# A change to a kernel

A Trainium2 kernel in raw Bass. Each change is traced through the code before it is run; then its result is given, and at the end why.

## The inputs

From the reference program:

~~~python
kernel_name = 'mk_adaln_attn_ffn_d2_seqx_r8_f1a274'
~~~

The reference program's inputs, by name, type and shape:

~~~text
x: float32 [4, 256, 256]
fside_BxSxS_0: float32 [4, 256, 256]
cond_512: float32 [4, 64]
L0_cond_w: float32 [256]
L0_cond_u: float32 [256]
L0_attn_Wq: float32 [256, 256]
L0_attn_Wk: float32 [256, 256]
L0_attn_Wv: float32 [256, 256]
L0_attn_Wo: float32 [256, 256]
L0_cond2_w: float32 [256]
L0_cond2_u: float32 [256]
L0_ffn_w1: float32 [1024, 256]
L0_ffn_g1: float32 [256]
L0_ffn_w2: float32 [1024, 256]
L0_ffn_g2: float32 [256]
L0_ffn_w3: float32 [256, 1024]
L0_ffn_g3: float32 [1024]
L1_cond_w: float32 [256]
L1_cond_u: float32 [256]
L1_attn_in_proj_w: float32 [1344, 256]
L1_attn_conv_w: float32 [768, 4]
L1_attn_conv_b: float32 [768]
L1_attn_dt_bias: float32 [64]
L1_attn_A_log: float32 [64]
L1_attn_D: float32 [64]
L1_attn_norm_w: float32 [512]
L1_attn_out_proj_w: float32 [256, 512]
L1_cond2_w: float32 [256]
L1_cond2_u: float32 [256]
L1_ffn_w_gate: float32 [8, 256]
L1_ffn_w1: float32 [8, 704, 256]
L1_ffn_w2: float32 [8, 256, 704]
L1_ffn_w3: float32 [8, 704, 256]
~~~

## The kernel

This version passes the check below. Parts that the changes do not touch are left out, as marked.

~~~python
import concourse.bass as bass
from concourse import mybir
from contextlib import ExitStack
from math import exp
P = 128
B, T, D = 4, 256, 256
N = B * T
CT = D // P
NT = N // P
HALF = 512
NCH = N // HALF
NH, HD = 16, 16
# ... lines 13 to 20 left out
HG = SH // 4
PROJ = DIN + DIN + 2 * NS + SH
NE, FF = 8, 704
BLK = N * 2 // P + NE - 1
# ... lines 25 to 35 stand in the diff
    FR = mybir.dt.float32r
    ALU = mybir.AluOpType
    ACT = mybir.ActivationFunctionType
    X = mybir.AxisListType.X
    with ExitStack() as ctx:
        def sb(name, shape, dt=F):
            return ctx.enter_context(nc.sbuf_tensor(name, shape, dt))
        def sem(name):
            return ctx.enter_context(nc.semaphore(name))
        ARENA = 30 * 1024
        arena_at = (nc.sbuf_base + 31) // 32 * 32
        arena = sb("arena", [P, ARENA])
# ... lines 48 to 53 left out
        R = sb("R", [P, 4, NCH, CT * HALF])
        ident = sb("ident", [P, P])
        identb = sb("identb", [P, P], BF)
        ones = sb("ones", [P, P])
        negmask = sb("negmask", [P, P], BF)
# ... lines 59 to 65 left out
        iota = sb("iota", [P, NE])
# ... lines 67 to 153 left out
        st = [arena[:, 29 * K + 512 * i:29 * K + 512 * (i + 1)] for i in range(2)]
        anegb = sb("anegb", [P, SH])
        anegj = sb("anegj", [P, HG])
        def placed(name, words, shape, dt):
# ... lines 158 to 184 stand in the diff
        top = sb("top", [P, NT, NE])
        tix = sb("tix", [P, NT, NE], U32)
# ... lines 187 to 205 stand in the diff
            return PS[:, i, 0:n]
# ... lines 207 to 227 stand in the diff
            def done(ins, name=own):
                count[name] = count.get(name, 0) + 1
                ins.then_inc(S[name], 1)
                eng.wait_ge(S[name], count[name])
# ... lines 232 to 234 left out
        def _(sp):
            def load(dst, src, group):
                sp.dma_start(dst, src).then_inc(ld[group], 16)
# ... lines 238 to 245 left out
            for n, m in (("ident", ident), ("negmask", negmaskf), ("ugt", ugt), ("tri", tri),
                         ("step", step), ("iota", iota)):
                load(m[:], a[n], "const")
            load(wqkvo, a["wqkvo"], "attn")
            load(hmask[:], a["hmask"], "attn")
# ... lines 251 to 288 stand in the diff
            def gate_add(i, k):
                c = i % 2
                g, nf, nb, df, db = sums[i == 1]
# ... lines 292 to 306 left out
            pool.wait_ge(ld["attn"], 32)
            pool.wait_ge(S["act_q"], 4)
            def masked(u):
                i, g = divmod(u, 4)
                if u >= QRING:
                    pool.wait_ge(S["pe_sc"], u - QRING + 1)
# ... lines 313 to 332 left out
            pool.wait_ge(S["dve_scale"], 1)
            pool.wait_ge(S["pool_z2"], 2)
            for c in range(2):
                pool.tensor_tensor(zs[c][1], zz[c][1], per_token(iscale[:, 1, :], c, D), ALU.mult).then_inc(S["pool_zs"], 1)
            for i in range(NT):
                pool.wait_ge(S["dve_h"], 2 * i + 2)
                pool.tensor_tensor(z3[:, i, :], hh[i % 2], gb[:, 2 * D:2 * D + H], ALU.mult).then_inc(S["pool_z3"], 1)
            def steps(i):
                if i >= 1:
                    pool.wait_ge(S["pe_seg"], 2 * i)
                pool.tensor_tensor(stp, dAj[:, i, :, :].unsqueeze(3).broadcast_to([P, NC, HG, Q]),
                                   step[:].unsqueeze(1).unsqueeze(1).broadcast_to([P, NC, HG, Q]),
                                   ALU.mult).then_inc(S["pool_stp"], 1)
                if i >= 1:
                    pool.wait_ge(S["pe_e"], i)
                pool.tensor_copy(dAe.rearrange("p (h j q) -> p h j q", h=HG, j=4),
                                 dA[:, i, :].rearrange("p (j h) -> p h j", j=4).unsqueeze(3).broadcast_to([P, HG, 4, SP_]))\
                    .then_inc(S["pool_dae"], 1)
            pool.wait_ge(S["dve_A"], 6)
            pool.memset(xbd[0].rearrange("p c h j q -> p (c h j q)"), 0.0).then_inc(S["pool_zero"], 1)
            pool.wait_ge(S["dve_dt"], 2)
            pool.wait_ge(S["dve_ddt"], 1)
            steps(0)
            pool.wait_ge(S["pe_dt"], 1)
            pool.wait_ge(S["pe_gate"], 8)
            pool.wait_ge(S["pe_xbc"], 6)
            pool.memset(xbd[1].rearrange("p c h j q -> p (c h j q)"), 0.0).then_inc(S["pool_zero"], 1)
            pool.memset(xbd[2].rearrange("p c h j q -> p (c h j q)"), 0.0).then_inc(S["pool_zero"], 1)
            steps(1)
            for i in range(NT):
                pool.wait_ge(S["act_seg"], 2 * i + 2)
                pool.wait_ge(S["dve_gm"], i + 1)
                pool.tensor_tensor(lm[i % MRING], lm[i % MRING], gm.unsqueeze(2).broadcast_to([P, NC, HG, Q]), ALU.mult)\
# ... lines 366 to 387 stand in the diff
            sc = nc.scalar
            LN_EXP = "natural_log_exp_and_others"
            sc.preload_act_table(ACT.Sigmoid)
            act.wait_ge(S["pe_cond"], 1)
            sc.activation(tf[:], bank(7, B), ACT.Sigmoid).then_inc(S["act_cond"], 1)
            sc.preload_act_table_set(LN_EXP)
            act.wait_ge(ld["small"], 64)
            done(sc.activation(ew[:], wu[:, :, 0, :], ACT.Exp))
            sc.activation(ew[:], ew[:], ACT.Exp, scale=-1.0).then_inc(S["act_exw"], 1)
            for ct in range(CT):
                act.wait_ge(S["dve_fmin"], ct + 1)
                sc.activation(ek[:, ct, :], ek[:, ct, :], ACT.Exp).then_inc(S["act_ek"], 1)
# ... lines 400 to 407 left out
            def reciprocal_guess(i):
# ... lines 409 to 411 left out
                sc.activation(db, db, ACT.Exp, scale=-1.0).then_inc(S["act_guess"], 1)
            bonus(0)
            bonus(1)
            act.wait_ge(ld["ffn"], 48)
# ... lines 416 to 419 left out
            def sigmoid_x(m, c):
                act.wait_ge(ld["x"], 16)
                if m:
                    act.wait_ge(S["dve_x"], [0, 4, X_ATT + 4, X_FFN + 2][m] + c * [0, 4, 4, 2][m])
                sc.activation(A[:, :, c * HALF:(c + 1) * HALF], xT[:, :, c * HALF:(c + 1) * HALF], ACT.Sigmoid)\
                    .then_inc(S["act_sg"], 1)
# ... lines 426 to 435 left out
            for i in range(4):
                act.wait_ge(S["pe_q"], i + 1)
                sc.activation(qT[:, i % 2, (i // 2) * HALF:(i // 2 + 1) * HALF], bank(i % 2), ACT.Copy,
                              scale=HD ** -0.5).then_inc(S["act_q"], 1)
# ... lines 440 to 542 left out
            def conv_start(k):
                act.wait_ge(S["pe_xbc"], k + 1)
                n = XBC_BANK[k]
                done(sc.activation(xc[:, k, :], PSB[:, n * HALF:(n + 2) * HALF], ACT.Identity,
                                   scale=convw[:, k, 3:4], bias=convb[:, k:k + 1]), "act_cv")
# ... lines 548 to 553 left out
            for k in range(6):
# ... lines 555 to 559 left out
                act.wait_ge(S["dve_cv"], k + 1)
                sc.activation(xc[:, k, :], xc[:, k, :], ACT.Silu).then_inc(S["act_xc"], 1)
            def squares(i):
                act.wait_ge(S["dve_hg"], i + 1)
                tok = slice(i * P, (i + 1) * P)
                sc.activation(xc[:, 0:XT, tok], ya[:, :, tok], ACT.Square).then_inc(S["act_hg2"], 1)
            for i in range(NT):
                if i >= MRING:
                    act.wait_ge(S["pe_yd"], i - MRING + 1)
                for h in range(2):
                    act.wait_ge(S["pe_seg"], 2 * i + h + 1)
                    sc.activation(lm[i % MRING].rearrange("p c h t -> p (c h t)")[:, h * K:(h + 1) * K], PSB[:, 0:2 * HALF],
                                  ACT.Exp).then_inc(S["act_seg"], 1)
                act.wait_ge(S["pe_e"], i + 1)
                if i >= 2:
                    act.wait_ge(S["dve_yo"], i - 1)
                sc.activation(es[i % 2], bank(2), ACT.Exp).then_inc(S["act_e"], 1)
                act.wait_ge(S["pe_tok"], i + 1)
                tok = slice(i * P, (i + 1) * P)
                for k in range(XT):
                    sc.activation(xc[:, k, tok], xc[:, k, tok], ACT.Copy, scale=dskip[:, k:k + 1]).then_inc(S["act_skip"], 1)
# ... lines 581 to 584 left out
            def root_of_half(c):
                act.wait_ge(S["dve_v2"], c + 1)
                sc.activation(rsb, rsb, ACT.Sqrt).then_inc(S["act_sq2"], 1)
# ... lines 588 to 633 stand in the diff
            v = nc.vector
            dve.wait_ge(ld["f"], 16)
            for ct in range(CT):
                done(v.tensor_scalar(ek[:, ct, :], fT[:, ct, :], 30.0, None, ALU.min), "dve_fmin")
# ... lines 638 to 644 left out
            dve.wait_ge(ld["small"], 64)
# ... lines 646 to 653 left out
            def gate_step(i, k):
# ... lines 655 to 658 left out
                if k == 0:
                    four = [P, CT, B // NCH, T]
# ... lines 661 to 682 left out
            def gate(m, c):
                dve.wait_ge(S["act_sg"], 2 * m + c + 1)
                a_ = A[:, :, c * HALF:(c + 1) * HALF]
                done(v.tensor_tensor(a_, a_, R[:, m, c, :].rearrange("p (a n) -> p a n", a=CT), ALU.mult), "dve_A")
# ... lines 687 to 694 left out
                done(v.tensor_tensor(wtmp[:], wtmp[:], wsc[:], ALU.mult), "dve_ln")
            def keys_values(c):
                for mt in range(CT):
                    dve.wait_ge(S["pe_k"], CT * c + mt + 1)
                    done(v.tensor_copy(kT[:, mt, c * HALF:(c + 1) * HALF], bank(2 + mt)), "dve_k")
                for i in range(4 * c, 4 * c + 4):
                    dve.wait_ge(S["pe_v"], i + 1)
                    done(v.tensor_copy(vv[:, i, :, 0:HD], bank(4 + i % 4, D).rearrange("p (h d) -> p h d", h=NH)), "dve_v")
# ... lines 703 to 720 left out
            def ternary(w):
                dve.wait_ge(S["act_tanh"], w + 1)
                done(v.tensor_scalar(wter[:, w, :], R[:, 1 + w].rearrange("p c n -> p (c n)"), MAGIC, MAGIC,
                                     ALU.add, ALU.subtract), "dve_tern")
            done(v.memset(vv[:, :, :, HD:VW], 1.0))
# ... lines 726 to 733 stand in the diff
                sl = xT[:, :, i * P:(i + 1) * P]
                done(v.tensor_tensor(sl, sl, PS[:, 7, 256:512].rearrange("p (a n) -> p a n", a=CT), ALU.add), "dve_x")
            def normalise(i):
                dve.wait_ge(S["pe_z"], 4 * (i + 1))
                zp = PS[:, 6, 0:NH * VW].rearrange("p (h d) -> p h d", h=NH)
                done(v.reciprocal(rinv[:, i % 2, :], zp[:, :, HD]))
                if i >= 2:
                    dve.wait_ge(S["pe_zt"], i - 1)
                done(v.tensor_tensor(zn[i % 2].rearrange("p (h d) -> p h d", h=NH), zp[:, :, 0:HD],
                                     rinv[:, i % 2, :].unsqueeze(2).broadcast_to([P, NH, HD]), ALU.mult), "dve_zn")
            for u in range(32):
# ... lines 745 to 747 left out
                dve.wait_ge(S["pe_sc"], u + 1)
                if u >= 2:
                    dve.wait_ge(S["act_exp"], 4 * (u - 1))
                src = PSB[:, 2 * (u % 2) * HALF:(2 * (u % 2) + 2) * HALF].rearrange("p (j s) -> p j s", j=4)
                done(v.tensor_reduce(nmx[:, u % 2, :], src[:, :, 0:P * (tt + 1)], X, ALU.max, negate=True), "dve_max")
# ... lines 753 to 780 left out
            done(v.tensor_scalar(msq[:], ss[:], 1.0 / D, 1e-8, ALU.mult, ALU.add), "dve_var")
# ... lines 782 to 791 left out
            done(v.scalar_tensor_tensor(iscale[:], ipeak[:], 127.0, r1, ALU.mult, ALU.mult), "dve_scale")
# ... lines 793 to 803 left out
                done(v.tensor_tensor(sl, sl, PS[:, 5, 0:256].rearrange("p (a n) -> p a n", a=2), ALU.add), "dve_x")
# ... lines 805 to 820 left out
                    done(v.tensor_scalar(msq3[:, t], ss3[:, t], 1.0 / H, 1e-8, ALU.mult, ALU.add), "dve_var3")
# ... lines 822 to 827 left out
                    done(v.scalar_tensor_tensor(iscale3[:, t], iscale3[:, t], 127.0, rms3[:, t], ALU.mult, ALU.mult), "dve_scale3")
# ... lines 829 to 848 left out
            done(v.tensor_tensor(dA, dt, anegb[:].unsqueeze(1).broadcast_to([P, NT, SH]), ALU.mult), "dve_dt")
# ... lines 850 to 859 left out
                    done(v.tensor_tensor(ddt, dt, t1.rearrange("p (i h) -> p i h", i=NT), ALU.mult), "dve_ddt")
# ... lines 861 to 877 left out
                    done(v.tensor_tensor(hjp(xdd[i % 2]), hjp(xt), nat(ddt[:, i, :]), ALU.mult), "dve_tok")
# ... lines 879 to 898 left out
                done(v.tensor_tensor(st[n], st[n], bank(7), ALU.add), "dve_s")
            def mean_of_half(c):
                dve.wait_ge(S["pe_var"], c + 1)
                done(v.tensor_scalar(rsb, bank(c), 1.0 / DIN, 1e-5, ALU.mult, ALU.add), "dve_v2")
# ... lines 903 to 905 left out
            def gated(i):
                yt = ya[:, :, i * P:(i + 1) * P]
                dve.wait_ge(S["pe_yd"], i + 1)
                done(v.tensor_tensor(yt, yo[i % 2].rearrange("p (a n) -> p a n", a=XT),
                                     bank(6).rearrange("p (a n) -> p a n", a=XT), ALU.add), "dve_y")
                dve.wait_ge(S["act_skip"], 4 * (i + 1))
                done(v.tensor_tensor(yt, yt, xc[:, 0:XT, i * P:(i + 1) * P], ALU.add))
                done(v.tensor_tensor(yt, yt, sg[:, :, i * P:(i + 1) * P], ALU.mult), "dve_hg")
# ... lines 914 to 916 left out
            for i in range(NT):
                for c in range(NC):
                    state(i, c)
                    if i % 2 and c == NC - 1 and i + 1 < NT:
                        dve.wait_ge(S["pe_yo"], 4 * i + 3)
# ... lines 922 to 926 left out
                dve.wait_ge(S["pe_yo"], 4 * (i + 1))
                dve.wait_ge(S["act_e"], i + 1)
                done(v.tensor_tensor(yo[i % 2], es[i % 2], bank(3), ALU.mult), "dve_yo")
# ... lines 930 to 933 left out
            def finish(ch):
                for mt in range(CT):
                    k = 2 * ch + mt
                    dve.wait_ge(S["pe_op"], k + 1)
# ... lines 938 to 1016 stand in the diff
            def acc(dst, pairs, name=None):
                for n, (l, r) in enumerate(pairs):
                    last = mm(dst, l, r, start=(n == 0), stop=(n == len(pairs) - 1))
                if name:
                    last.then_inc(S[name], 1)
                return last
            pe.wait_ge(ld["small"], 64)
# ... lines 1024 to 1026 left out
            pe.wait_ge(ld["attn"], 32)
            pe.wait_ge(ld["const"], 6 * 16)
            for ch in range(NCH):
                pe.wait_ge(S["dve_A"], ch + 1)
                for mt in range(CT):
                    for qk in range(2):
                        if ch:
                            pe.wait_ge(S["act_q" if qk == 0 else "dve_k"], mt + 1)
# ... lines 1035 to 1038 left out
                for i in range(4 * ch, 4 * ch + 4):
                    if ch:
                        pe.wait_ge(S["dve_v"], i - 3)
                    acc(bank(4 + i % 4, D), [(A[:, kt, i * P:(i + 1) * P], wqkvo[:, 2, kt, :]) for kt in range(CT)], "pe_v")
            def scores(u):
# ... lines 1044 to 1046 left out
                if u >= 2:
                    pe.wait_ge(S["act_exp"], 4 * (u - 1))
# ... lines 1049 to 1270 left out
            for i in range(NT):
                for c in range(NC):
# ... lines 1273 to 1276 left out
                    pe.wait_ge(S["dve_tok"], i + 1)
                    pe.wait_ge(S["dve_s"], 8 * (i // 2) + 4 * (i % 2) + c + 1)
                    if i and c == 0:
                        pe.wait_ge(S["dve_yo"], i)
# ... lines 1281 to 1286 left out
                    last.then_inc(S["pe_yo"], 1)
# ... lines 1288 to 1300 left out
            def logits(c):
                pe.wait_ge(S["dve_A"], 7 + c)
                for i in range(4 * c, 4 * c + 4):
                    acc(PS[:, c, (i % 4) * NE:(i % 4 + 1) * NE], [(A[:, kt, i * P:(i + 1) * P], wgate[:, kt, :]) for kt in range(CT)], "pe_lg")
            def token_rows(c):
                for i in range(4):
# ... lines 1307 to 1325 stand in the diff
                        n = (6 - 4 * c) * HALF + i * D + ct * P
                        last = nc.tensor.transpose(PSB[:, n:n + P], xT[:, ct, (4 * c + i) * P:(4 * c + i + 1) * P], ident[:])
                last.then_inc(S["pe_xtok"], 1)
# ... lines 1329 to 1342 stand in the diff
                    pe.wait_ge(S["act_xbt"], b)
                else:
                    pe.wait_ge(S["act_xtok"], 1)
                for k in range(CT):
                    last = nc.tensor.transpose(PS[:, 6, k * P:(k + 1) * P], xin[:, b % RING, k * P:(k + 1) * P], ident[:])
                last.then_inc(S["pe_xbt"], 1)
            def up_block(b):
                w, u = ring[:, b % RING, :], 3 * (b % 2)
                pe.wait_ge(ld_ring[b % RING], 16 * (b // RING + 1))
                pe.wait_ge(S["act_xbt"], b + 1)
                if b >= 2:
                    pe.wait_ge(S["dve_hb"], b - 1)
                def tile(dst, t):
# ... lines 1356 to 1371 stand in the diff
                    pe.wait_ge(S["act_xtok"], 1)
                h = hb[b % 2]
                last = acc(bank(7, D), [(h[:, f * P:(f + 1) * P], w[:, f, :]) for f in range(5)]
                           + [(h[0:64, 640:768], w[0:64, 5, :])])
                last.then_inc(S["pe_y"], 1)
            turn_block(0)
            pe.wait_ge(S["act_xtok"], 2)
# ... lines 1379 to 1392 left out
def arrange(x):
    import numpy as np
    f4 = np.float32
# ... lines 1396 to 1399 left out
    def rows(v):
        return np.ascontiguousarray(np.broadcast_to(v, (P,) + v.shape))
# ... lines 1402 to 1425 left out
    def up(w):
        return w.transpose(0, 2, 1).reshape(NE, CT, P, FF)
    w1, w3 = up(x["L1_ffn_w1"]), up(x["L1_ffn_w3"])
    full = FF // P * P
    both = np.concatenate([w1[..., :full], w3[..., :full], w1[..., full:], w3[..., full:]], 3)
    dn = np.zeros((NE, FT * P, D), f4)
# ... lines 1432 to 1444 stand in the diff
    o["negmask"] = np.where(r[None, :] > r[:, None], -3.3e38, 0.0).astype(f4)
    same = (r[:, None] // Q) == (r[None, :] // Q)
    o["ugt"] = (same & (r[:, None] > r[None, :])).astype(f4)
    o["tri"] = (same & (r[:, None] <= r[None, :])).astype(f4)
    o["cones"] = np.ascontiguousarray(np.broadcast_to(((r[:, None] // Q) == np.arange(NC)[None, :])[:, :, None], (P, NC, P))).astype(f4)
    o["step"] = ((r[:, None] % Q) <= np.arange(Q)[None, :]).astype(f4)
    o["notfirst"] = rows((np.arange(T) > 0).astype(f4))
    o["hmask"] = ((r[:, None] // HD) == np.arange(8)[None, :]).astype(f4)
    o["iota"] = rows(np.arange(NE, dtype=f4))
    return {k: np.ascontiguousarray(v) for k, v in o.items()}
# ... lines 1455 to 1463 stand in the diff
    from concourse.bass_utils import run_bass_kernel_spmd
    arrays = arrange({k: np.asarray(v) for k, v in inputs.items()})
    nc = bacc.Bacc("TRN2", target_bir_lowering=False, num_devices=1)
# ... lines 1467 to 1470 stand in the diff
~~~

## The check

Each version is built for the chip and then run in the instruction-level simulator with its race detector on. The run must end, and the outputs must be finite and agree with the reference within bounds. A version can fail by a data race, a semaphore race, a deadlock, NaN or inf, wrong values, a read of memory that it has not written, or a refusal by the build. The simulator fills memory that was never written with NaN and refuses most reads of bytes that still belong to an earlier tile.

## Change 1, to the kernel above

~~~diff
--- before.py
+++ after.py
@@ -25,11 +25,12 @@
 FT = 6
 UPW = 11 * P
 EW = CT * UPW + FT * D
-ROW = D + 4
 RING = 4
+YB = 4
+OUT = 2 * N
 E30 = exp(30.0)
 MAGIC = 1.5 * 2.0 ** 23
-def build(nc, a, slots, out):
+def build(nc, a, arow, ypair, out):
     F = mybir.dt.float32
     BF = mybir.dt.bfloat16
     U32 = mybir.dt.uint32
@@ -158,27 +159,30 @@
             return nc.alloc_sbuf_tensor_at(name, shape, dt, offset=arena_at + 4 * words)
         ring = arena[:, 0:RING * EW].rearrange("p (r n) -> p r n", r=RING)
         o = RING * EW
-        rows = arena[:, o:o + NT * ROW].rearrange("p (i n) -> p i n", i=NT)
-        o += NT * ROW
+        rows = arena[:, o:o + NT * D].rearrange("p (i n) -> p i n", i=NT)
+        o += NT * D
         xtok = arena[:, o:o + NT * D].rearrange("p (i n) -> p i n", i=NT)
         o += NT * D
         assert o <= 24 * K + 512
         o = 25 * K
-        xin = arena[:, o:o + RING * ROW].rearrange("p (r n) -> p r n", r=RING)
-        o += RING * ROW
+        xin = arena[:, o:o + RING * D].rearrange("p (r n) -> p r n", r=RING)
+        o += RING * D
         xbT = [arena[:, o + 256 * i:o + 256 * (i + 1)].rearrange("p (k n) -> p k n", k=CT) for i in range(2)]
         o += 512
         sl = [arena[:, o + 768 * i:o + 768 * (i + 1)] for i in range(2)]
         o += 2 * 768
-        yb = [arena[:, o + 256 * i:o + 256 * (i + 1)] for i in range(2)]
-        o += 512
+        yb = [arena[:, o + 256 * i:o + 256 * (i + 1)] for i in range(YB)]
+        o += 256 * YB
         assert o <= 30 * K
         hb = [R[:, 0].rearrange("p c n -> p (c n)")[:, 768 * i:768 * (i + 1)] for i in range(2)]
-        dummy = sb("spare_row", [P, ROW])
-        ids = sb("ids", [P, NT], U32)
-        e1024 = sb("e1024", [P, NE])
-        c64 = sb("c64", [P, NE])
+        spent_gate = R[:, 1].rearrange("p c n -> p (c n)")
+        posoh = spent_gate[:, 0:1024].bitcast(BF).rearrange("p (s i n) -> p s i n", s=2, i=NT)
+        tokv = spent_gate[:, 1024:1024 + 2 * NT * BLK].bitcast(BF).rearrange("p (s i v b) -> p s i v b", s=2, i=NT, v=2)
+        y01 = [arena[:, NT * D * s:NT * D * (s + 1)].rearrange("p (i n) -> p i n", i=NT) for s in range(2)]
         biota = sb("biota", [P, BLK])
+        iop = sb("iop", [P, P])
+        pcol = sb("pcol", [P, 1])
+        tcol = sb("tcol", [P, 2, NT])
         ub = sb("ub", [P, P], BF)
         oneb = sb("oneb", [P, P], BF)
         lg = sb("lg", [P, NT, NE])
@@ -187,19 +191,24 @@
         tixf = sb("tixf", [P, NT, NE])
         oh = sb("oh", [P, 2, NT, NE])
         mb = sb("mb", [P, NT, NE], BF)
-        rank = sb("rank", [P, 4, NE])
-        pick = sb("pick", [P, 2, 4, NE])
-        slotf = sb("slotf", [P, 2, NT])
-        slot = sb("slot", [P, 2, NT], U32)
+        pick = sb("pick", [P, 2, NT, NE])
+        rnk = sb("rnk", [P, 2, NT])
+        pos = sb("pos", [P, 2, NT])
+        quo = sb("quo", [P, 2, NT])
+        blk = sb("blk", [P, 2, NT])
+        delta = sb("delta", [P, NT])
+        wt = sb("wt", [P, 2, NT])
+        here = sb("here", [P, 2, NT, BLK])
         nblk = sb("nblk", [P, NE])
         bend = sb("bend", [P, NE])
         bst = sb("bst", [P, NE])
         ble = sb("ble", [P, BLK, NE])
-        bin_ = sb("bin", [P, BLK, NE])
-        bval = sb("bval", [P, BLK, NE])
-        tabf = sb("tabf", [P, 2, BLK])
-        tab = sb("tab", [P, 2, BLK], U32)
-        wcol = sb("wcol", [P, 2, 1])
+        tabf = sb("tabf", [P, BLK])
+        tab = sb("tab", [P, BLK], U32)
+        idf = sb("idf", [P, BLK])
+        spare = sb("spare", [P, BLK])
+        oid = sb("oid", [P, BLK], U32)
+        gid = sb("gid", [P, BLK], U32)
         PS = ctx.enter_context(nc.psum_tensor("PS", [P, 8, HALF], F))
         PSB = PS[:, :, :].rearrange("p b n -> p (b n)")
         def bank(i, n=HALF):
@@ -207,21 +216,21 @@
         ld = {k: sem("ld_" + k) for k in ("x", "f", "const", "small", "ffn", "attn", "ssd", "gb", "cones", "route")}
         ld_ring = [sem(f"ld_ring{i}") for i in range(RING)]
         ld_xin = [sem(f"ld_xin{i}") for i in range(RING)]
-        st_init = sem("st_init")
+        ld_dn = [sem(f"ld_dn{i}") for i in range(RING)]
+        ld_y = [sem(f"ld_y{i}") for i in range(2)]
         st_row = sem("st_row")
-        st_x = sem("st_x")
         st_y = sem("st_y")
+        st_out = sem("st_out")
         NAMES = """pool_qm dve_self act_self pool_self pe_cond act_cond dve_fmin act_euk dve_fc dve_den act_guess dve_R
             dve_scan pool_den pool_num dve_g dve_nf act_wabs act_ek pe_wsum dve_winv act_tanh dve_tern act_exw
-            act_atanh dve_ln act_sg dve_A pe_q pe_k pe_v act_q dve_k dve_v pe_sc dve_max act_exp pe_pt act_pt
-            pe_z dve_zn pe_zt act_zt pe_wo dve_x pe_at act_atok pool_z2 act_ss dve_var act_sqrt dve_scale
-            pool_zs dve_xq pe_xqt act_xqt pe_h act_sw dve_h act_ss3 pool_z3 dve_var3 act_sqrt3 dve_scale3 act_y3
-            dve_hq pe_hqt act_hqt pe_o act_o pe_ot pe_gate act_gate pe_xbc act_cv dve_cv act_xc pe_dt dve_dtx
-            act_sp2 dve_dt pe_dec act_dec act_cd dve_ddt pool_zero pe_tok dve_xbd dve_tok pool_stp pool_dae
-            pe_seg act_seg dve_gm pool_m pe_e act_e pe_yd pe_yo dve_yo dve_y pe_sl dve_s act_skip dve_hg act_hg2
-            act_opw pe_var dve_v2 act_sq2 pe_op pe_lg dve_mask dve_delta act_w1 dve_row pe_rank dve_slot dve_tab
-            pe_atok act_rows pe_xtok act_xtok pe_xbt act_xbt pe_up1 pe_up2 pe_up3 act_si dve_hb dve_w pe_y act_y
-            dve_const""".split()
+            act_atanh dve_ln act_sg dve_A pe_q pe_k pe_v act_q dve_k dve_v pe_sc dve_max act_exp pe_pt act_pt pe_z
+            dve_zn pe_zt act_zt pe_wo dve_x pe_at act_atok pool_z2 act_ss dve_var act_sqrt dve_scale pool_zs dve_xq
+            pe_xqt act_xqt pe_h act_sw dve_h act_ss3 pool_z3 dve_var3 act_sqrt3 dve_scale3 act_y3 dve_hq pe_hqt
+            act_hqt pe_o act_o pe_ot pe_gate act_gate pe_xbc act_cv dve_cv act_xc pe_dt dve_dtx act_sp2 dve_dt pe_dec
+            act_dec act_cd dve_ddt pool_zero pe_tok dve_xbd dve_tok pool_stp pool_dae pe_seg act_seg dve_gm pool_m
+            pe_e act_e pe_yd pe_yo dve_yo dve_y pe_sl dve_s act_skip dve_hg act_hg2 act_opw pe_var dve_v2 act_sq2
+            pe_op pe_lg dve_mask pe_rank dve_tab pe_xtok act_xtok pe_xbt act_xbt act_si dve_hb pe_y act_y dve_tokv
+            pe_ids dve_gid dve_out pe_up""".split()
         S = {n: sem(n) for n in NAMES}
         def chained(eng, own):
             count = {}
@@ -251,38 +260,38 @@
             for n, m in (("inproj", inproj), ("outproj", outproj), ("convw", convw), ("convb", convb), ("dtb", dtb),
                          ("alog", alog), ("alogj", alogj), ("dskip", dskip), ("normw", normw), ("wgate", wgate)):
                 load(m[:], a[n], "ssd")
-            for n, m in (("dummy", dummy), ("ids", ids), ("e1024", e1024), ("c64", c64), ("biota", biota)):
+            for n, m in (("biota", biota), ("iop", iop), ("pcol", pcol), ("tcol", tcol)):
                 load(m[:], a[n], "route")
-            sp.wait_ge(ld["route"], 5 * 16)
-            sp.dma_start(slots.rearrange("k p n -> p k n"), dummy[:].unsqueeze(1).broadcast_to([P, 8 * NE + 1, ROW]))\
-                .then_inc(st_init, 16)
-            sp.dma_start(out[N:N + P, :], dummy[:, 0:D]).then_inc(st_init, 16)
             sp.wait_ge(S["dve_R"], 8)
             sp.wait_ge(S["act_euk"], 16)
             load(gb, a["gb"], "gb")
             sp.wait_ge(S["pe_sc"], 32)
             load(cones[:], a["cones"], "cones")
             for c in range(2):
-                sp.wait_ge(S["act_xtok"], c + 1)
-                sp.dma_start(out[512 * c:512 * (c + 1), :].rearrange("(i p) n -> p i n", p=P), xtok[:, 4 * c:4 * c + 4, :])\
-                    .then_inc(st_x, 16)
+                sp.wait_ge(S["act_atok"], c + 3)
+                sp.dma_start(arow[512 * c:512 * (c + 1), :].rearrange("(i p) n -> p i n", p=P), rows[:, 4 * c:4 * c + 4, :])\
+                    .then_inc(st_row, 16)
+            sp.wait_ge(S["pe_op"], 4)
             sp.wait_ge(S["dve_tab"], 1)
-            sp.wait_ge(S["pe_op"], 4)
             for b in range(BLK):
                 r = b % RING
                 if b >= RING:
                     sp.wait_ge(S["pe_y"], b - RING + 1)
-                e = sp.value_load(tab[0:1, 0, b:b + 1], min_val=0, max_val=NE - 1)
-                sp.dma_start(ring[:, r, :], a["moe"][bass.ds(e, 1), :, :].rearrange("e p n -> (e p) n")).then_inc(ld_ring[r], 16)
-                if b == 0:
-                    sp.wait_ge(st_row, 16 * 2 * NT)
-                if b >= RING:
-                    sp.wait_ge(S["act_y"], b - RING + 1)
-                    sp.wait_ge(st_y, 16 * (b - RING + 1))
-                k = sp.value_load(tab[0:1, 1, b:b + 1], min_val=0, max_val=8 * NE)
-                sp.dma_start(xin[:, r, :], slots[bass.ds(k, 1), :, :].rearrange("e p n -> (e p) n")).then_inc(ld_xin[r], 16)
-            sp.wait_ge(st_x, 32)
+                e = sp.value_load(tab[0:1, b:b + 1], min_val=0, max_val=NE - 1)
+                we = a["moe"][bass.ds(e, 1), :, :].rearrange("e p n -> (e p) n")
+                sp.dma_start(ring[:, r, 0:CT * UPW], we[:, 0:CT * UPW]).then_inc(ld_ring[r], 16)
+                sp.dma_start(ring[:, r, CT * UPW:EW], we[:, CT * UPW:EW]).then_inc(ld_dn[r], 16)
             sp.wait_ge(st_y, 16 * BLK)
+            for c in range(2):
+                h = slice(4 * c, 4 * c + 4)
+                for s in range(2):
+                    sp.dma_start(y01[s][:, h, :], ypair[N * s + 512 * c:N * s + 512 * (c + 1), :]
+                                 .rearrange("(i p) n -> p i n", p=P)).then_inc(ld_y[c], 16)
+            for i in range(0, NT, 2):
+                sp.wait_ge(S["dve_out"], i + 2)
+                sp.dma_start(out[P * i:P * (i + 2), :].rearrange("(i p) n -> p i n", p=P), xtok[:, i:i + 2, :])\
+                    .then_inc(st_out, 16)
+            sp.wait_ge(st_out, 16 * NT // 2)
         @block.gpsimd
         def _(pool):
             done = chained(pool, "pool_self")
@@ -366,22 +375,21 @@
                     .then_inc(S["pool_m"], 1)
                 if i + 2 < NT:
                     steps(i + 2)
-            pool.wait_ge(st_init, 32)
-            for i in range(NT):
-                pool.wait_ge(S["dve_slot"], i // 4 + 1)
-                pool.wait_ge(S["act_rows"], i // 4 + 1)
-                pool.wait_ge(S["dve_row"], i // 4 + 1)
-                for c in range(2):
-                    pool.indirect_dma_start(slots.rearrange("k p n -> (k p) n"),
-                                            bass.IndirectOffsetOnAxis(ap=slot[:, c, i:i + 1], axis=0),
-                                            rows[:, i, :], None).then_inc(st_row, 16)
-            pool.wait_ge(st_x, 32)
+            def gather(b):
+                if b >= RING:
+                    pool.wait_ge(S["pe_xbt"], b - RING + 1)
+                pool.indirect_dma_start(xin[:, b % RING, :], None, arow,
+                                        bass.IndirectOffsetOnAxis(ap=gid[:, b:b + 1], axis=0)).then_inc(ld_xin[b % RING], 16)
+            pool.wait_ge(st_row, 32)
+            pool.wait_ge(S["dve_gid"], 1)
+            for b in range(RING):
+                gather(b)
             for b in range(BLK):
                 pool.wait_ge(S["act_y"], b + 1)
-                if b:
-                    pool.wait_ge(st_y, 16 * b)
-                pool.indirect_dma_start(out, bass.IndirectOffsetOnAxis(ap=xin[:, b % RING, D:D + 1].bitcast(U32), axis=0),
-                                        yb[b % 2], None, compute_op=ALU.add).then_inc(st_y, 16)
+                pool.indirect_dma_start(ypair, bass.IndirectOffsetOnAxis(ap=oid[:, b:b + 1], axis=0),
+                                        yb[b % YB], None).then_inc(st_y, 16)
+                if b + RING < BLK:
+                    gather(b + RING)
         @block.scalar
         def _(act):
             done = chained(act, "act_self")
@@ -588,46 +596,49 @@
             root_of_half(0)
             squares(NT - 1)
             root_of_half(1)
-            for c in range(2):
-                sigmoid_x(3, c)
-                act.wait_ge(S["pe_atok"], c + 1)
-                sc.activation(rows[:, 4 * c:4 * c + 4, 0:D], PSB[:, (6 - 2 * c) * HALF:(8 - 2 * c) * HALF].rearrange("p (i n) -> p i n", i=4),
-                              ACT.Copy).then_inc(S["act_rows"], 1)
-            for c in range(2):
-                act.wait_ge(S["dve_delta"], c + 1)
-                sc.activation(rows[:, 4 * c:4 * c + 4, D + 2], slotf[:, 0, 4 * c:4 * c + 4], ACT.Sigmoid)\
-                    .then_inc(S["act_w1"], 1)
-            for c in range(2):
+            def token_rows(c):
+                act.wait_ge(S["pe_at"], c + 3)
+                sc.activation(rows[:, 4 * c:4 * c + 4, :], PSB[:, (6 - 2 * c) * HALF:(8 - 2 * c) * HALF].rearrange("p (i n) -> p i n", i=4),
+                              ACT.Copy).then_inc(S["act_atok"], 1)
+            def token_x(c):
                 act.wait_ge(S["pe_xtok"], c + 1)
                 sc.activation(xtok[:, 4 * c:4 * c + 4, :], PSB[:, (6 - 4 * c) * HALF:(8 - 4 * c) * HALF].rearrange("p (i n) -> p i n", i=4),
                               ACT.Copy).then_inc(S["act_xtok"], 1)
+            sigmoid_x(3, 0)
+            sigmoid_x(3, 1)
+            token_rows(0)
+            token_rows(1)
+            token_x(0)
+            token_x(1)
+            act.wait_ge(S["dve_mask"], 2)
+            sc.activation(wt[:, 0, :], delta[:], ACT.Sigmoid)
+            sc.activation(wt[:, 1, :], delta[:], ACT.Sigmoid, scale=-1.0).then_inc(S["act_xtok"], 1)
             sc.preload_act_table(ACT.Silu)
             def turned_block(b):
                 act.wait_ge(S["pe_xbt"], b + 1)
                 if b >= 2:
-                    act.wait_ge(S["pe_up3"], b - 1)
+                    act.wait_ge(S["pe_up"], 3 * (b - 1))
                 sc.activation(xbT[b % 2].rearrange("p k n -> p (k n)"), bank(6, 256), ACT.Copy).then_inc(S["act_xbt"], 1)
             def silu_block(b):
                 if b >= 2:
                     act.wait_ge(S["dve_hb"], b - 1)
-                act.wait_ge(S["pe_up1"], b + 1)
+                act.wait_ge(S["pe_up"], 3 * b + 1)
                 sc.activation(sl[b % 2][:, 0:512], bank(3 * (b % 2)), ACT.Silu).then_inc(S["act_si"], 1)
-                act.wait_ge(S["pe_up2"], b + 1)
+                act.wait_ge(S["pe_up"], 3 * b + 2)
                 sc.activation(sl[b % 2][:, 512:768], bank(3 * (b % 2) + 1, 256), ACT.Silu).then_inc(S["act_si"], 1)
-            def weighted(b):
+            def result(b):
                 act.wait_ge(S["pe_y"], b + 1)
-                act.wait_ge(S["dve_w"], b + 1)
-                if b >= 2:
-                    act.wait_ge(st_y, 16 * (b - 1))
-                sc.activation(yb[b % 2], bank(7, 256), ACT.Copy, scale=wcol[:, b % 2, :]).then_inc(S["act_y"], 1)
+                if b >= YB:
+                    act.wait_ge(st_y, 16 * (b - YB + 1))
+                sc.activation(yb[b % YB], bank(7, 256), ACT.Copy).then_inc(S["act_y"], 1)
             turned_block(0)
             for b in range(BLK):
                 silu_block(b)
                 if b + 1 < BLK:
                     turned_block(b + 1)
                 if b:
-                    weighted(b - 1)
-            weighted(BLK - 1)
+                    result(b - 1)
+            result(BLK - 1)
         @block.vector
         def _(dve):
             done = chained(dve, "dve_self")
@@ -726,8 +737,8 @@
             dve.wait_ge(ld["const"], 6 * 16)
             done(v.tensor_copy(identb[:], ident[:]))
             done(v.tensor_copy(negmask[:], negmaskf))
-            done(v.tensor_scalar(ub[:], negmask[:], 0.0, None, ALU.is_lt), "dve_const")
-            done(v.tensor_copy(oneb[:], ones[:]), "dve_const")
+            done(v.tensor_scalar(ub[:], negmask[:], 0.0, None, ALU.is_lt))
+            done(v.tensor_copy(oneb[:], ones[:]))
             keys_values(1)
             def add_attention(i):
                 dve.wait_ge(S["pe_wo"], i + 1)
@@ -938,79 +949,96 @@
                     done(v.tensor_tensor(t1, bank((2, 4, 5, 3)[k]), rsb, ALU.mult))
                     add_x(t1, mt, ch, "dve_x")
             b48 = [P, 4, NE]
-            def top_two(c):
+            def top_values(c):
                 h = slice(4 * c, 4 * c + 4)
                 dve.wait_ge(S["pe_lg"], 4 * (c + 1))
                 done(v.tensor_copy(lg[:, h, :], bank(c, 4 * NE).rearrange("p (i e) -> p i e", i=4)))
                 for i in range(4 * c, 4 * c + 4):
                     done(v.max(top[:, i, :], lg[:, i, :]))
+            def top_two(c):
+                h = slice(4 * c, 4 * c + 4)
+                for i in range(4 * c, 4 * c + 4):
                     done(v.max_index(tix[:, i, :], top[:, i, :], lg[:, i, :]))
                 done(v.tensor_copy(tixf[:, h, 0:2], tix[:, h, 0:2]))
                 for s in range(2):
                     done(v.tensor_tensor(oh[:, s, h, :], iota[:].unsqueeze(1).broadcast_to(b48),
                                          tixf[:, h, s:s + 1].broadcast_to(b48), ALU.is_equal))
+                done(v.tensor_tensor(delta[:, h], top[:, h, 0], top[:, h, 1], ALU.subtract))
                 done(v.tensor_tensor(mb[:, h, :], oh[:, 0, h, :], oh[:, 1, h, :], ALU.add), "dve_mask")
-                done(v.tensor_tensor(slotf[:, 0, h], top[:, h, 1], top[:, h, 0], ALU.subtract), "dve_delta")
-                done(v.tensor_copy(rows[:, h, D].bitcast(U32), ids[:, h]))
-                done(v.tensor_copy(rows[:, h, D + 1], tixf[:, h, 0]))
             def places(c):
                 h = slice(4 * c, 4 * c + 4)
-                dve.wait_ge(S["pe_rank"], c + 1)
-                done(v.tensor_tensor(rank[:], bank(c, 4 * NE).rearrange("p (i e) -> p i e", i=4),
-                                     e1024[:].unsqueeze(1).broadcast_to(b48), ALU.add))
+                dve.wait_ge(S["pe_rank"], 2 * c + 1)
                 for s in range(2):
-                    done(v.tensor_tensor(pick[:, s], rank[:], oh[:, s, h, :], ALU.mult))
-                dve.wait_ge(S["act_w1"], c + 1)
-                done(v.tensor_reduce(slotf[:, :, h], pick[:], X, ALU.add))
-                done(v.tensor_copy(slot[:, :, h], slotf[:, :, h]), "dve_slot")
-                done(v.tensor_scalar(rows[:, h, D + 3], rows[:, h, D + 2], -2.0, 1.0, ALU.mult, ALU.add), "dve_row")
+                    done(v.tensor_tensor(pick[:, s, h, :], bank(c, 4 * NE).rearrange("p (i e) -> p i e", i=4), oh[:, s, h, :], ALU.mult))
+                done(v.tensor_reduce(rnk[:, :, h], pick[:, :, h, :], X, ALU.add))
+                done(v.tensor_scalar(quo[:, :, h], rnk[:, :, h], 1.0 / P, -63.5 / P, ALU.mult, ALU.add))
+                done(v.tensor_scalar(quo[:, :, h], quo[:, :, h], MAGIC, MAGIC, ALU.add, ALU.subtract))
+                done(v.scalar_tensor_tensor(pos[:, :, h], quo[:, :, h], -float(P), rnk[:, :, h], ALU.mult, ALU.add))
+                four = [P, 4, P]
+                for s in range(2):
+                    done(v.tensor_tensor(posoh[:, s, h, :], iop[:].unsqueeze(1).broadcast_to(four),
+                                         pos[:, s, h].unsqueeze(2).broadcast_to(four), ALU.is_equal))
             def blocks():
                 bb = [P, BLK, NE]
+                dve.wait_ge(S["pe_rank"], 2)
                 done(v.tensor_scalar(nblk[:], PS[:, 1, 4 * NE:5 * NE], 1.0 / P, 63.5 / P, ALU.mult, ALU.add))
                 done(v.tensor_scalar(nblk[:], nblk[:], MAGIC, MAGIC, ALU.add, ALU.subtract))
                 done(v.tensor_tensor_scan(bend[:], ones[:, 0:NE], nblk[:], 0.0, ALU.mult, ALU.add))
+                done(v.tensor_tensor(ble[:], bend[:].unsqueeze(1).broadcast_to(bb), biota[:].unsqueeze(2).broadcast_to(bb), ALU.is_le))
+                done(v.tensor_reduce(tabf[:], ble[:], X, ALU.add))
+                done(v.tensor_scalar(tab[:], tabf[:], NE - 1.0, None, ALU.min), "dve_tab")
                 done(v.tensor_tensor(bst[:], bend[:], nblk[:], ALU.subtract))
-                n = biota[:].unsqueeze(2).broadcast_to(bb)
-                done(v.tensor_tensor(ble[:], bend[:].unsqueeze(1).broadcast_to(bb), n, ALU.is_le))
-                done(v.tensor_tensor(bin_[:], bst[:].unsqueeze(1).broadcast_to(bb), n, ALU.is_le))
-                done(v.tensor_tensor(bin_[:], bin_[:], ble[:], ALU.subtract))
-                done(v.tensor_tensor(bval[:], bin_[:], iota[:].unsqueeze(1).broadcast_to(bb), ALU.mult))
-                done(v.tensor_reduce(tabf[:, 0, :], bval[:], X, ALU.add))
-                done(v.tensor_tensor(bst[:], c64[:], bst[:], ALU.subtract))
-                done(v.tensor_tensor(bval[:], bst[:].unsqueeze(1).broadcast_to(bb), n, ALU.add))
-                done(v.tensor_tensor(bval[:], bval[:], bin_[:], ALU.mult))
-                done(v.tensor_reduce(tabf[:, 1, :], bval[:], X, ALU.add))
-                done(v.tensor_copy(tab[:, 0, :], tabf[:, 0, :]))
-                done(v.tensor_scalar(tab[:, 1, :], tabf[:, 1, :], 8.0 * NE, None, ALU.add), "dve_tab")
+            def tokens_of_blocks():
+                each = [P, 2 * NT, NE]
+                done(v.tensor_tensor(pick[:].rearrange("p s i e -> p (s i) e"), oh[:].rearrange("p s i e -> p (s i) e"),
+                                     bst[:].unsqueeze(1).broadcast_to(each), ALU.mult))
+                done(v.tensor_reduce(blk[:], pick[:], X, ALU.add))
+                done(v.tensor_tensor(blk[:], blk[:], quo[:], ALU.add))
+                each = [P, 2 * NT, BLK]
+                done(v.tensor_tensor(here[:].rearrange("p s i b -> p (s i) b"), biota[:].unsqueeze(1).broadcast_to(each),
+                                     blk[:].rearrange("p s i -> p (s i)").unsqueeze(2).broadcast_to(each), ALU.is_equal))
+                done(v.tensor_tensor(tokv[:].rearrange("p s i v b -> p (s i) v b")[:, :, 0, :], here[:].rearrange("p s i b -> p (s i) b"),
+                                     tcol[:].rearrange("p s i -> p (s i)").unsqueeze(2).broadcast_to(each), ALU.mult))
+                done(v.tensor_scalar(tokv[:].rearrange("p s i v b -> p (s i) v b")[:, :, 1, :], here[:].rearrange("p s i b -> p (s i) b"),
+                                     pcol[:], None, ALU.mult), "dve_tokv")
+                dve.wait_ge(S["pe_ids"], 1)
+                done(v.tensor_copy(spare[:], PS[:, 0, 64 + BLK:64 + 2 * BLK]))
+                done(v.scalar_tensor_tensor(idf[:], PS[:, 0, 64:64 + BLK], float(P), spare[:], ALU.mult, ALU.add))
+                done(v.tensor_scalar(spare[:], idf[:], 0.0, pcol[:], ALU.is_equal, ALU.mult))
+                done(v.scalar_tensor_tensor(oid[:], idf[:], float(OUT), spare[:], ALU.add, ALU.add))
+                done(v.tensor_scalar(gid[:], oid[:], N - 1, None, ALU.bitwise_and), "dve_gid")
             finish(0)
             mean_of_half(1)
             root_to_inverse(1)
             gate(3, 0)
             finish(1)
+            top_values(0)
+            gate(3, 1)
             top_two(0)
-            gate(3, 1)
+            top_values(1)
+            top_two(1)
             places(0)
-            top_two(1)
+            blocks()
             places(1)
-            blocks()
+            tokens_of_blocks()
             def hidden_block(b):
                 h, u = hb[b % 2], 3 * (b % 2)
-                dve.wait_ge(ld_xin[b % RING], 16 * (b // RING + 1))
-                if b >= 2:
-                    dve.wait_ge(S["act_y"], b - 1)
-                xr = xin[:, b % RING, :]
-                done(v.tensor_scalar(wcol[:, b % 2, :], xr[:, D + 1:D + 2], tabf[:, 0, b:b + 1], xr[:, D + 3:D + 4],
-                                     ALU.is_equal, ALU.mult))
-                done(v.tensor_tensor(wcol[:, b % 2, :], wcol[:, b % 2, :], xr[:, D + 2:D + 3], ALU.add), "dve_w")
                 if b >= 2:
                     dve.wait_ge(S["pe_y"], b - 1)
                 dve.wait_ge(S["act_si"], 2 * b + 2)
                 done(v.tensor_tensor(h[:, 512:640], sl[b % 2][:, 512:640], PS[:, u + 1, 256:384], ALU.mult))
                 done(v.tensor_tensor(h[0:64, 640:768], PS[64:128, u + 1, 128:256], sl[b % 2][0:64, 640:768], ALU.mult))
-                dve.wait_ge(S["pe_up3"], b + 1)
+                dve.wait_ge(S["pe_up"], 3 * b + 3)
                 done(v.tensor_tensor(h[:, 0:512], sl[b % 2][:, 0:512], bank(u + 2), ALU.mult), "dve_hb")
             for b in range(BLK):
                 hidden_block(b)
+            dve.wait_ge(S["act_xtok"], 3)
+            for i in range(NT):
+                if i % 4 == 0:
+                    dve.wait_ge(ld_y[i // 4], 32)
+                for s in range(2):
+                    done(v.scalar_tensor_tensor(xtok[:, i, :], y01[s][:, i, :], wt[:, s, i:i + 1], xtok[:, i, :],
+                                                ALU.mult, ALU.add), "dve_out" if s else "dve_self")
         @block.tensor
         def _(pe):
             mm = nc.tensor.matmul
@@ -1307,19 +1335,20 @@
                     for ct in range(CT):
                         n = (6 - 2 * c) * HALF + i * D + ct * P
                         last = nc.tensor.transpose(PSB[:, n:n + P], A[:, ct, (4 * c + i) * P:(4 * c + i + 1) * P], ident[:])
-                last.then_inc(S["pe_atok"], 1)
+                last.then_inc(S["pe_at"], 1)
             def ranks(c):
                 pe.wait_ge(S["dve_mask"], c + 1)
-                if c == 0:
-                    pe.wait_ge(S["dve_const"], 2)
+                if c:
+                    acc(PS[:, 1, 4 * NE:5 * NE], [(oneb[:], mb[:, k, :]) for k in range(NT)], "pe_rank")
                 o = bank(c, 4 * NE).rearrange("p (i e) -> p i e", i=4)
-                m = mb[:, 4 * c:4 * c + 4, :]
                 for i in range(4):
                     for k in range(4 * c + i + 1):
                         last = mm(o[:, i, :], ub[:] if k == 4 * c + i else oneb[:], mb[:, k, :], start=(k == 0), stop=(k == 4 * c + i))
-                if c:
-                    last = acc(PS[:, 1, 4 * NE:5 * NE], [(oneb[:], mb[:, k, :]) for k in range(NT)])
                 last.then_inc(S["pe_rank"], 1)
+            def block_tokens():
+                pe.wait_ge(S["dve_tokv"], 1)
+                acc(PS[:, 0, 64:64 + 2 * BLK], [(posoh[:, s, i, :], tokv[:, s, i, :, :].rearrange("p v b -> p (v b)"))
+                                                for s in range(2) for i in range(NT)], "pe_ids")
             def token_x(c):
                 for i in range(4):
                     for ct in range(CT):
@@ -1329,14 +1358,15 @@
             logits(0)
             pe.wait_ge(S["dve_y"], NT)
             token_rows(0)
+            logits(1)
             ranks(0)
-            logits(1)
             pe.wait_ge(S["dve_x"], X_SSD)
             token_rows(1)
             ranks(1)
-            pe.wait_ge(S["act_rows"], 1)
+            pe.wait_ge(S["act_atok"], 3)
             token_x(0)
             token_x(1)
+            block_tokens()
             def turn_block(b):
                 pe.wait_ge(ld_xin[b % RING], 16 * (b // RING + 1))
                 if b:
@@ -1356,16 +1386,17 @@
                     return acc(dst, [(w[:, k * UPW + t * P:k * UPW + (t + 1) * P], xbT[b % 2][:, k, :]) for k in range(CT)])
                 for t in range(4):
                     last = tile(PS[:, u, t * P:(t + 1) * P], t)
-                last.then_inc(S["pe_up1"], 1)
+                last.then_inc(S["pe_up"], 1)
                 for n, t in enumerate((4, 10, 9)):
                     last = tile(PS[:, u + 1, n * P:(n + 1) * P], t)
-                last.then_inc(S["pe_up2"], 1)
+                last.then_inc(S["pe_up"], 1)
                 for t in range(4):
                     last = tile(PS[:, u + 2, t * P:(t + 1) * P], 5 + t)
-                last.then_inc(S["pe_up3"], 1)
+                last.then_inc(S["pe_up"], 1)
             def down_block(b):
                 w = ring[:, b % RING, CT * UPW:].rearrange("p (f n) -> p f n", f=FT)
                 pe.wait_ge(S["dve_hb"], b + 1)
+                pe.wait_ge(ld_dn[b % RING], 16 * (b // RING + 1))
                 if b:
                     pe.wait_ge(S["act_y"], b)
                 else:
@@ -1432,13 +1463,10 @@
     dn[:, :FF] = x["L1_ffn_w2"].transpose(0, 2, 1)
     o["moe"] = np.concatenate([both.transpose(0, 2, 1, 3).reshape(NE, P, CT * UPW),
                                dn.reshape(NE, FT, P, D).transpose(0, 2, 1, 3).reshape(NE, P, FT * D)], 2)
-    spare = np.zeros((P, ROW), f4)
-    spare.view(np.uint32)[:, D] = N + np.arange(P)
-    o["dummy"] = spare
-    o["ids"] = np.ascontiguousarray(np.arange(N, dtype=np.uint32).reshape(NT, P).T)
-    o["e1024"] = rows(1024 * np.arange(NE, dtype=f4))
-    o["c64"] = rows((8 * np.arange(NE) - 8 * NE).astype(f4))
     o["biota"] = rows(np.arange(BLK, dtype=f4))
+    o["iop"] = rows(np.arange(P, dtype=f4))
+    o["pcol"] = np.arange(P, dtype=f4).reshape(P, 1)
+    o["tcol"] = rows((np.arange(2 * NT) - 2 * NT).astype(f4).reshape(2, NT))
     r = np.arange(P)
     o["ident"] = np.eye(P, dtype=f4)
     o["ones"] = np.ones((P, P), f4)
@@ -1455,9 +1483,10 @@
 def program(nc, arrays):
     args = {n: nc.dram_tensor("in_" + n, v.shape, mybir.dt.from_np(v.dtype), kind="ExternalInput").ap()
             for n, v in arrays.items()}
-    out = nc.dram_tensor("out_0", (N + P, D), mybir.dt.float32, kind="ExternalOutput").ap()
-    slots = nc.dram_tensor("slots", (8 * NE + 1, P, ROW), mybir.dt.float32, kind="Internal").ap()
-    build(nc, args, slots, out)
+    out = nc.dram_tensor("out_0", (N, D), mybir.dt.float32, kind="ExternalOutput").ap()
+    arow = nc.dram_tensor("arow", (N, D), mybir.dt.float32, kind="Internal").ap()
+    ypair = nc.dram_tensor("ypair", (OUT + P, D), mybir.dt.float32, kind="Internal").ap()
+    build(nc, args, arow, ypair, out)
 def kernel(**inputs):
     import numpy as np
     import concourse.bacc as bacc
@@ -1467,4 +1496,4 @@
     program(nc, arrays)
     r = run_bass_kernel_spmd(nc, [{"in_" + n: v for n, v in arrays.items()}], core_ids=[0])
     got = r.results[0]["out_0"]
-    return np.ascontiguousarray(got[:N]).reshape(B, T, D)
+    return np.ascontiguousarray(got).reshape(B, T, D)
~~~

### Trace

1. The diff in order.
- Constants: `ROW` goes; `YB = 4` and `OUT = 2048` come.
- Arena: rows and xin shrink to D; yb gets four slots; `posoh` and `tokv` lie on `R[:, 1]`, `y01` on arena 0:4096.
- Semaphores: `ld_dn`, `ld_y[0..1]`, `st_out` are new; `st_init`, `st_x` go; `pe_up` replaces three names.
- SP: stores `rows` to `arow`, splits the weight loads, reads back `ypair`, stores `out`.
- Pool: gathers from `arow`, then a plain scatter to `ypair`; the wait on `st_y` before a scatter is gone.
- ACT: `token_rows`, `token_x`, `wt`, and `result` with a `st_y` wait.
- DVE: `top_values`/`top_two`, `places`, `blocks`, `tokens_of_blocks`, final combine.
- PE: `ranks` with two `pe_rank` increments, `block_tokens` in bank 0, `logits(1)` earlier.
- Host: new constants and DRAM tensors.

2. Does the arena fit? EW = 2*1408 + 6*256 = 4352; the ring is 17408 words; rows and xtok of 2048 each end at 21504, under 25088. From 25600: xin 1024, xbT 512, sl 1536, yb 1024, ending at 29696 = 29*1024, where `st` begins. `y01` needs 4096 words, inside ring slot 0. Closed.

3. Do `posoh` and `tokv` fit `R[:, 1]` (2048 words)? 1024 words are 2048 bf16 = 2*8*128. 2*8*23 = 368 words are 736 bf16 = 2*8*2*23. Both fit. Later users of `R[:, 1]` in omitted lines cannot be checked; `gate(1, c)` and `ternary` are DVE reads that precede.

4. Is the routing arithmetic right? For rank 127, 127/128 - 63.5/128 = 0.496 rounds to 0; for 128, 0.504 rounds to 1. A count of 1 gives 0.504, hence 1 block; 128 gives 1.496, hence 1. The id is 128*(8s+i-16)+p, from -2048 to -1; adding 2048 gives s*1024 + token. An empty place has id 0 and gets 2048+p. The gather index masks with 1023. The bf16 values stay at or under 127 and are exact. Every `ypair` row below 2048 is written once. `wt[0]` = sigmoid(top0-top1), `wt[1]` its complement. The values close.

5. Semaphores `pe_at`/`act_atok` now continue an earlier use, with waits at 3 and 4. The earlier increments are in omitted lines; the c+3 form agrees with two earlier increments of each. `ld_y[c]` gets two DMAs and is waited at its total of 32; `st_row` is waited at its total of 32; `st_out` at 64 for four stores. Each is a full total, so no partial count matters.

6. Can PE and the block loop deadlock? PE runs `logits(0)`, `token_rows(0)`, `logits(1)`, `ranks(0)`. `logits(1)` needs `dve_A` 8 from `gate(3, 1)`, which follows `top_values(0)`, which needs only `pe_lg` 4. `block_tokens` needs `dve_tokv`, reached after `pe_rank` 3. Pool pre-issues gathers 0..3; gather 4 follows scatter 0, which needs `act_y` 1, and PE block 0 needs only gathers 0 to 2. The last gather, 22, is issued after scatter 18. No cycle appears.

7. Banks at the turn: `up_block(0)` writes bank 0, which DVE read for ids. `turn_block(0)` waits on `ld_xin[0]`, whose gather waits on `dve_gid`, after that read. Closed. `token_x(0)` reuses banks 6 and 7 after `act_atok` 3.

8. `ranks(1)` puts the totals in bank 1 columns 32:40 and raises `pe_rank` to 2, then goes on with 26 matmuls into bank 1 columns 0:32. Meanwhile `blocks()` runs `dve.wait_ge(S["pe_rank"], 2)` and reads `PS[:, 1, 4 * NE:5 * NE]`. The third increment is awaited only in `places(1)`, which follows. Is anything else between? `places(0)` only needs 1. So a DVE read and TensorE writes share bank 1 on all quadrants with no order. The Trainium skill's PSUM page says such a pair collides even at disjoint columns. Whether they meet in time depends on how long `places(0)` takes against those 26 small matmuls; about eight chained DVE operations probably outlast them. A possible fault, not one certain on each schedule.

9. The Pool scatter: `pool.indirect_dma_start(ypair, ... yb[b % YB], None).then_inc(st_y, 16)`, with `pool.wait_ge(st_y, 16 * b)` removed. Does something else serialise scatters? Before scatter 1 Pool waits `act_y` 2 and, through gather 4, `pe_xbt` 1; neither follows from scatter 0's completion. So scatters 0 and 1 can be in flight together.

10. What counts on it? `act.wait_ge(st_y, 16 * (b - YB + 1))` in `result(b)`. At b = 4 it waits for 16 before overwriting `yb[0]`, the source of scatter 0. Scatters 1 to 3 raise the same semaphore by 16 each. At b = 10 it waits for 112, meant as scatters 0..6, while scatters 7..9 may be issued. At b = 22 it waits for 304 with scatters 19..21 possibly in flight. The DMA page says that two DMAs in flight sharing one semaphore can meet such a wait before the earlier one has landed, and that one engine does not order two DMAs' completion. The loads avoid this with `ld_ring[r]` and `ld_xin[r]`, one per slot; `st_y` has no such split. The old code was saved by the removed wait. No wait of Pool on `st_y` closes this any more.

11. Empty places: 23*128 - 2048 = 896 rows go to 2048+p, so several blocks write the same spare row. With scatters unordered these are write-after-write on `ypair`. No value is read from there, but the overlap is real. SP's read waits for 16*23, a total, so it is safe.

12. Weighing: arithmetic, space and progress hold. Three ordering questions remain: bank 1 around `pe_rank` 2, the spare rows, and the partial `st_y` waits. The partial `st_y` wait is structural and repeated for 19 blocks; the other two depend on timing or on unread rows. The forecast is a semaphore race on `st_y`, with a data race as the second possibility and a pass if the issue order on Pool's queue is credited.

Verdict before the run: it fails with a semaphore race (chance of passing: 33 in 100).

### Result

The version failed with a data race.

~~~text
PsumBankConflict: PSUM bank conflict (core 0): DVE READ(PS) and the earlier PE WRITE(PS) both use PSUM bank 1, partitions 0-31, and nothing orders them: the earlier instruction is PE instruction #2039 and engine DVE is only synchronized with PE instructions through #2013.
Prior Instruction I-6359 :  PE Matmult out=[dt.float32@PS_set+536:[[4096, 128], [1, 8]]] in=[dt.bfloat16@mb_set+56:[[64, 128], [1, 8]], dt.bfloat16@ub_set:[[128, 128], [1, 128]]] start_tensor_calc=False stop_tensor_calc=True tile_size=(128, 128) tile_position=(0, 0)  update:S[pe_rank]++1
Current Instruction I-3561 : DVE TensorScalarPtr wait:S[pe_rank]>=2 out=[dt.float32@nblk_set:[[8, 128], [1, 8]]] in=[dt.float32@PS_set+544:[[4096, 128], [1, 8]], 0.0078125, 0.49609375] op0=AluOpType.mult reverse0=False op1=AluOpType.add reverse1=False apply_transpose=False is_tensor_scalar_addr=False is_scalar_tensor_tensor=False is_tensor_tensor_scan=False negate_second_output=False  update:S[dve_self]++1
~~~

## Trying a fix

Step 8 found this fault. PE #2039 writes `PS_set+536`, column 24 of bank 1, and raises `pe_rank` to 3; the DVE read at `PS_set+544`, column 32, waits for 2, reached at #2013. The missing order is those 26 matmuls, so `blocks` must wait for 3.

~~~diff
--- before.py
+++ after.py
@@ -981,5 +981,5 @@
             def blocks():
                 bb = [P, BLK, NE]
-                dve.wait_ge(S["pe_rank"], 2)
+                dve.wait_ge(S["pe_rank"], 3)
                 done(v.tensor_scalar(nblk[:], PS[:, 1, 4 * NE:5 * NE], 1.0 / P, 63.5 / P, ALU.mult, ALU.add))
                 done(v.tensor_scalar(nblk[:], nblk[:], MAGIC, MAGIC, ALU.add, ALU.subtract))
~~~

The third increment sits on the last bank 1 matmul of `ranks(1)`, so the totals read follows every write there. PE needs only `dve_mask` 2 and `dve_x`, both raised before `blocks()`, so no cycle arises. The remaining risk was hidden behind this stop: unserialised scatters share `st_y`, waited at partial counts, and several write the same spare rows of `ypair`. Either could be reported next, which weighs about evenly against a pass. Chance of passing: 50 in 100.

The patched version failed with a data race.

~~~text
RaceCondition: Single-core race (core 0)
WRITE(ypair) without proper synchronization with prior op WRITE(ypair) that updates st_y to 16, but this WRITE only waited on st_y >= 0. Both are SDMA packets (numbered per (queue, engine) ring, over the whole run, in the order their producers registered them): prior is packet #4 on SWDGE queue 0 (qPoolDynamic) engine 10; current is packet #6 on SWDGE queue 0 (qPoolDynamic) engine 10: same ring (engine 10), but no packet from #4 up to (not including) #6 carries DMB or WB, and a bit on the later packet itself orders nothing before it. Remedy: DMB or WB on the earlier packet (or one between them [cut]
[cut]
~~~

### A second try, on top of the first

The bank 1 fault is gone; a second one that it hid shows, the overlap of step 11. Packets #4 and #6 of engine 10 on the Pool queue both write `ypair`, and the later write waited only on `st_y >= 0`; the message is cut in its remedy. Of 23*128 = 2944 places 2048 hold a pair; the other 896 go to rows 2048+p, so two partly filled blocks can name one row. The change removed the wait on `st_y` before the scatter. A repair must make each scatter's writes land before the next is issued. So the Pool wait is restored.

~~~diff
--- before.py
+++ after.py
@@ -387,4 +387,6 @@
             for b in range(BLK):
                 pool.wait_ge(S["act_y"], b + 1)
+                if b:
+                    pool.wait_ge(st_y, 16 * b)
                 pool.indirect_dma_start(ypair, bass.IndirectOffsetOnAxis(ap=oid[:, b:b + 1], axis=0),
                                         yb[b % YB], None).then_inc(st_y, 16)
~~~

Before scatter b the count must be 16*b, the full total of scatters 0 to b-1, so the spare rows are written in order and ACT's partial waits name finished scatters. The awaited scatters are already issued, so no cycle comes in, and gathers 0 to 3 still run ahead. The readback and combine, not reached before, rest on `st_y` 16*23 and totals of 32, which hold. Only an unseen fault in that tail or in omitted lines weighs against it. Chance of passing: 85 in 100.

The patched version passed the check.

The run confirms that both reported faults are gone, though not on a chip. The second message names `ypair` and no row. Its prior write raised `st_y` to 16, so it is scatter 0; whether block 0 has an empty place depends on inputs that are not printed. That the reported pair met on a spare row is therefore inferred, while the missing order between the scatters is what the message reports. The restored wait orders all scatters, spare rows included, and gives up their overlap; the wait for 3 gives up the early start of `blocks()`. "A repair must make each scatter's writes land before the next is issued" is too strict: spare rows per block would be another repair. "PE needs only `dve_mask` 2 and `dve_x`" is incomplete: `logits(1)` comes before `ranks(1)` and waits for `dve_A` 8, also raised before `blocks()`.

## Why change 1 failed

The rule for the first fault comes from the message and the Trainium skill's PSUM page: two engines on one bank and quadrant need an order, even at disjoint columns. In the kernel before the change one increment of `ranks(1)`, after both groups, covered the read.

The rule for the second: within one ring a write after an earlier write is not ordered, and nothing is ordered across engines. Two scatters that can name one row of `ypair` therefore need an order between them, as a wait on the first one's full count gives. Before the change Pool waited for `16 * b` on `st_y` ahead of each scatter after the first, and that ordered its accumulating writes to `out`.

By the PSUM page an overlap on a chip raises `PSUM_COLLISION`, and the colliding read mostly gets wrong data. Whether the eight DVE operations of `places(0)` outlast the PE work is not run.

The trace in hindsight. Step 8 found the exact pair and the 26 matmuls, then demoted it: "Whether they meet in time depends on how long `places(0)` takes". The check asks for an order, and the printed waits give none past `pe_rank` 2, so the failure needs no unlucky schedule. Step 8's own finding that nothing orders the pair should have decided it.

Step 11 found that unordered scatters can write one row, with 896 empty places on 128 spare rows, and step 12 set it aside because it touched "unread rows". That no one reads a row does not order two writes to it; the second run stopped at two writes to `ypair` with no order.

Step 12 therefore ranked wrongly in putting the partial `st_y` waits first. Its "a pass if the issue order on Pool's queue is credited" fails too: that order does not order two scatters' writes and does not touch the bank 1 pair. No run reported them; the patched version restores the wait before each scatter, so the increments of two scatters no longer mix. Step 9 rightly saw that its removal left scatters 0 and 1 unordered.

To carry over. When a change splits one semaphore increment into two so a consumer can start earlier, check which PSUM bank the producer still writes after the first; judge the pair by waits, not by estimated durations. When a change drops a wait between DMAs, check whether their destinations can overlap, unread rows included.
